# A change to a kernel

A Trainium2 kernel in raw Bass. Each change is traced through the code before it is run; then its result is given, and at the end why.

## The inputs

From the reference program:

~~~python
kernel_name = 'mk_adaln_ffn_d2_seqx_r2_0e5e32'
~~~

The reference program's inputs, by name, type and shape:

~~~text
x: float32 [32, 128, 1024]
itok_B_1_198: int32 [32]
itok_B_0_6: int32 [32]
L0_cond_weights: float32 [200, 128, 128]
L0_ffn_gate_w: float32 [64, 1024]
L0_ffn_wg: float32 [64, 1024, 384]
L0_ffn_wu: float32 [64, 1024, 384]
L0_ffn_wd: float32 [64, 384, 1024]
L1_cond_W: float32 [1024, 1024]
L1_cond_A: float32 [8, 16, 1024]
L1_cond_Bm: float32 [8, 1024, 16]
L1_cond_scalings: float32 [8]
L1_ffn_base_w: float32 [1024, 1024]
L1_ffn_base_b: float32 [1024]
L1_ffn_router_w: float32 [8, 1024]
L1_ffn_router_b: float32 [8]
L1_ffn_lora_A: float32 [8, 1024, 16]
L1_ffn_lora_B: float32 [8, 16, 1024]
~~~

## The kernel

This version passes the check below. Parts that the changes do not touch are left out, as marked.

~~~python
from contextlib import ExitStack
import concourse.bass as bass
from concourse import mybir
F32 = mybir.dt.float32
F32R = mybir.dt.float32r
BF16 = mybir.dt.bfloat16
I32 = mybir.dt.int32
ALU = mybir.AluOpType
ACT = mybir.ActivationFunctionType
AX_X = mybir.AxisListType.X
P = 128
NB = 32
D = 1024
E = 64
I = 384
CAP = 256
TOK = NB * P
NA = 8
R = 16
NX = D + NA + NA * R
# ... lines 21 to 24 left out
UN = 1536
NRAW = 4
# ... lines 27 to 36 stand in the diff
    def mark(self, ins):
        self.n += 1
        ins.then_inc(self.sem, 1)
        return self.n
    def link(self, ins):
        self.eng.wait_ge(self.sem, self.mark(ins))
def adaln_ffn_kernel(nc, x, cond, adap, w0, gate_w, wg, wu, wd, W, A, Bm, scal,
# ... lines 44 to 47 left out
    yd = nc.dram_tensor("yd", (TOK + P, D), F32, kind="Internal").ap()
    yd4 = yd.rearrange("t (f s) -> (t f) s", f=4)
    wdr = nc.dram_tensor("wdr", (TOK + P, E), F32, kind="Internal").ap()
    acc = nc.dram_tensor("accd", (TOK + P, D), F32, kind="Internal").ap()
# ... lines 52 to 55 left out
    with ExitStack() as ctx:
        def sb(name, shape, dt, stack=None):
            return (stack or ctx).enter_context(nc.sbuf_tensor(name, shape, dt))
        def sem(name):
            return ctx.enter_context(nc.semaphore(name))
        ps = ctx.enter_context(nc.psum_tensor("ps", [P, 8, 512], F32))
        def bank(b, a=0, z=512, p=P):
            return ps[0:p, b, a:z]
        ident = sb("ident", [P, P], F32)
# ... lines 65 to 67 left out
        slot = sb("slot", [P, 2], F32)
        dum = sb("dum", [P, 1], F32)
        pf = sb("pf", [P, 1], F32)
        t128 = sb("t128", [P, 2, E], F32)
        rowi = sb("rowi", [P, 2 * E], I32)
        toki = sb("toki", [P, 2 * E], I32)
# ... lines 74 to 77 left out
        f4 = sb("f4", [P, 2], F32)
# ... lines 79 to 81 left out
        raw = sb("raw", [P, NRAW, UN], F32, moe)
# ... lines 83 to 90 left out
        tokf = sb("tokf", [P, 4, 2], F32, moe)
# ... lines 92 to 94 left out
        sil = sb("sil", [P, CAP], F32, moe)
        prod = sb("prod", [P, CAP], F32, moe)
        G = sb("G", [P, 2, 2, P], F32, moe)
        Gj = sb("Gj", [P, 2, P], F32, moe)
        cnt = sb("cnt", [P, 2], F32, moe)
# ... lines 100 to 127 left out
        top8 = sb("m8", [P, 4, 8], F32, rt)
# ... lines 129 to 134 left out
        c0s = sb("c0s", [NB2, P + 2], BF16, rt)
        oh1 = sb("oh1", [NB2, CAP], BF16, rt)
        oh = sb("oh", [NB2, CAP], BF16, rt)
# ... lines 138 to 151 left out
        Xg = sb("Xg", [P, 2, 4, 256], F32, moe)
        XR = sb("XR", [P, 2, 4, 8, 32], F32, moe)
        XX = sb("XX", [P, 2, 8, 2 * CAP], F32R, moe)
# ... lines 155 to 165 left out
        BL = sb("BL", [P, 8, NX], F32R, pre)
        pre.close()
        def xin(i):
            n = i // 4
            if i % 4 < NS or n == NB // 4 - 1:
                return xt[:, i % 4, :]
            if n < 5:
                return xkA[:, n, :] if n < 2 else xkB[:, n - 2, :]
            return (xkC if n == 5 else xkD)[:, 0, :]
# ... lines 175 to 180 left out
        m8 = sb("m8a", [P, 2, NX], F32R)
# ... lines 182 to 185 left out
        xas = sb("xas", [P, P], F32)
# ... lines 187 to 190 left out
        z2 = sb("z2", [P, 14], F32)
# ... lines 192 to 211 left out
        def abank(f):
            return 3 + 4 * f
# ... lines 214 to 219 stand in the diff
        d_ts = [sem(f"d_ts{i}") for i in range(4)]
        d_wy = sem("d_wy")
        s_c0, s_oh, s_g0, s_rc = sem("s_c0"), sem("s_oh"), sem("s_g0"), sem("s_rc")
# ... lines 223 to 231 left out
        s_cte, s_cb, s_idx = sem("s_cte"), sem("s_cb"), sem("s_idx")
        d_raw = [sem(f"d_raw{i}") for i in range(NRAW)]
        s_H, s_L, s_up, s_dn = sem("s_H"), sem("s_L"), sem("s_up"), sem("s_dn")
        s_tq, s_f, s_c2, s_gs = sem("s_tq"), sem("s_f"), sem("s_c2"), sem("s_gs")
        s_hh, s_hl = sem("s_hh"), sem("s_hl")
        s_x0, s_h0 = sem("s_x0"), sem("s_h0")
        s_sl, s_hp, s_out, s_tok, s_wc = sem("s_sl"), sem("s_hp"), sem("s_out"), sem("s_tok"), sem("s_wc")
        d_g = [sem(f"d_g{i}") for i in range(2)]
        d_xg = [sem(f"d_xg{i}") for i in range(2)]
        d_wg = [sem(f"d_wg{i}") for i in range(2)]
        s_vt, s_vh, s_vl, s_i4, s_gwp = sem("s_vt"), sem("s_vh"), sem("s_vl"), sem("s_i4"), sem("s_gwp")
# ... lines 243 to 253 left out
        s_xh, s_xl = sem("s_xh"), sem("s_xl")
        s_xa, s_xat, s_xah, s_xal = sem("s_xa"), sem("s_xat"), sem("s_xah"), sem("s_xal")
# ... lines 256 to 264 stand in the diff
                pos[(k, e)] = len(units)
                units.append((k, e))
        for e in range(E):
            stream(["gA", "uA", "gB", "uB", "dA", "dB"] if e >= 2 else ["gA", "gB", "uA", "uB", "dA", "dB"], e)
        def unit_src(n):
            k, e = units[n]
            h = 0 if k[1] == "A" else 1
            if k[0] == "d":
                return wd[e].rearrange("(j p) h -> p j h", p=P)[:, :, h * 512:(h + 1) * 512]
            v = (wg if k[0] == "g" else wu)[e].rearrange("(p k) i -> p k i", k=8)
            return v[:, 4 * h:4 * h + 4, :]
# ... lines 276 to 281 stand in the diff
                eng.wait_ge(s_dn, 4 * (e + 1))
# ... lines 283 to 288 stand in the diff
            return 0 if j < 3 else 1 if j < 5 else 2
        def bcast(ap1, n):
# ... lines 291 to 293 left out
        def _(eng):
            def load_t(i):
                eng.dma_start(xin(i), x_r[i * P:(i + 1) * P, :]).then_inc(d_x[i % 4], 16)
# ... lines 297 to 303 left out
                eng.dma_start(scp[R * a:R * a + R, :],
                              scal[a:a + 1].rearrange("(a n) -> a n", a=1).to_broadcast([R, 1])).then_inc(d_bc, 16)
# ... lines 306 to 319 stand in the diff
                if i < NB:
                    if i >= 4:
                        eng.wait_ge(s_Y, 2 * (i - 3))
                        if i % 4 < NS:
                            eng.wait_ge(d_as[i % 4], 16 * (i // 4))
                    if i >= 3:
                        load_t(i)
                if i == NB - 1:
                    eng.wait_ge(s_zr, 1)
                    for dst in (yd, acc):
                        eng.dma_start(dst[TOK:TOK + P, :].rearrange("p (q s) -> p q s", q=4),
                                      zrow[:, :].unsqueeze(1).to_broadcast([P, 4, 256])).then_inc(d_z, 16)
                    eng.dma_start(wdr[TOK:TOK + P, :], zrow[:, 0:E]).then_inc(d_z, 16)
                    eng.dma_start(tab[E * NB:E * NB + 1, :], zrow[0:1, 0:P]).then_inc(d_z, 16)
                if i >= 1 and (i - 1) % 4 < NS:
# ... lines 335 to 357 stand in the diff
                        eng.dma_start(laR[:, :, e, :],
                                      lora_A[e].rearrange("(q p) r -> p q r", p=P)).then_inc(d_la, 16)
# ... lines 360 to 372 left out
            eng.wait_ge(s_L, len(units) - 2)
# ... lines 374 to 376 left out
            eng.wait_ge(s_L, len(units))
# ... lines 378 to 383 left out
            eng.dma_start(ar, A.rearrange("a r d -> (a r) d")).then_inc(d_ab, 16)
# ... lines 385 to 426 left out
            for t in range(4, NB + 6):
                if 6 <= t < NB + 5:
                    eng.wait_ge(s_fin, 2 * (t - 5))
                    eng.dma_start(out_r[(t - 6) * P:(t - 5) * P, :], osb[:, t % 3, :]).then_inc(d_o[t % 3], 16)
                if t < NB:
                    eng.dma_start(x1[:, t % 6, :], acc[t * P:(t + 1) * P, :]).then_inc(d_x1[t % 6], 16)
# ... lines 433 to 435 left out
            for n, g in enumerate((2, 0, 1)):
                a, z = CG[g][0], min(CG[g][1], D)
                eng.wait_ge(s_fin, 2 * t + 1 + n)
# ... lines 439 to 442 left out
        def _(eng):
            ch = Count(eng, s_pc)
# ... lines 445 to 457 left out
            for b in range(NB):
                if b >= 16:
                    eng.wait_ge(s_Y, 2 * (b - 15))
                eng.indirect_dma_start(wall[:, b % 16, :], None, w0_r,
                                       bass.IndirectOffsetOnAxis(ap=cidx[:, b:b + 1], axis=0))\
                   .then_inc(d_w[wgroup[b]], 16)
            ch.link(eng.memset(comp[:, :], 1.0))
            eng.affine_select(out=comp[:, :], in_=comp[:, :], compare_op=ALU.is_ge, fill=0.0,
                              base=-1, pattern=[[-1, P]], channel_multiplier=1)
# ... lines 467 to 498 stand in the diff
                    i = 2 * q + c
                    eng.indirect_dma_start(Xg[:, c, q, :], None, yd4,
                                           bass.IndirectOffsetOnAxis(ap=idx4[:, e % 4, i:i + 1], axis=0))\
                       .then_inc(d_xg[c], 16)
            def gather_w(e):
                if e >= 2:
                    eng.wait_ge(s_wc, e - 1)
                else:
                    eng.wait_ge(d_wy, 16 * NB // 4)
                for c in range(2):
                    eng.indirect_dma_start(Wg[:, e % 2, c, :], None, wdr,
                                           bass.IndirectOffsetOnAxis(ap=toki[:, c * E + e:c * E + e + 1], axis=0))\
                       .then_inc(d_wg[e % 2], 16)
            def scatter(e):
                if e >= 1:
                    eng.wait_ge(d_sc, 32 * e)
                else:
                    for s in range(2):
                        eng.wait_ge(d_ak[s], 16 * len(KEPT[s]))
                for c in range(2):
# ... lines 519 to 542 stand in the diff
                    gather_x(e + 2, 1)
                    gather_w(e + 2)
            eng.wait_ge(d_sc, 32 * E)
            def gather_a(t):
# ... lines 547 to 550 left out
                eng.indirect_dma_start(ats[:, t % 2, :], None, atd,
                                       bass.IndirectOffsetOnAxis(ap=aidx[:, t:t + 1], axis=0)).then_inc(d_ga[t % 2], 16)
            def gather_m(t):
                if t >= 2:
                    eng.wait_ge(s_k8, t - 1)
                eng.indirect_dma_start(m8[0:3 * R, t % 2, :].bitcast(F32), None, m8d,
                                       bass.IndirectOffsetOnAxis(ap=midx[0:3 * R, t:t + 1], axis=0))\
                   .then_inc(d_gm[t % 2], 16)
# ... lines 559 to 567 stand in the diff
            eng.wait_ge(d_bi, 32)
            def add_bias(t):
                eng.wait_ge(d_x1[t % 6], 16 * (t // 6 + 1))
                eng.tensor_tensor(x1[:, t % 6, :], x1[:, t % 6, :], bias[:, :], ALU.add).then_inc(s_pb, 1)
# ... lines 572 to 579 left out
        def _(eng):
# ... lines 581 to 637 left out
                           start=True, stop=True).then_inc(s_cum, 1)
            def direct_counts():
# ... lines 640 to 646 stand in the diff
                    mm = eng.matmul(ps[q, 1, P:P + E], macc[:, 0:NB, e], ones[:, 0:E], start=True, stop=True)
# ... lines 648 to 657 stand in the diff
                p, odd = divmod(i - 3, 2)
# ... lines 659 to 673 left out
            def keep_busy(n):
                for _ in range(n):
                    eng.matmul(bank(0, 0, P), ident[:, :], ident[:, :], start=True, stop=True)
            def turn_0():
                eng.wait_ge(s_yr, NB)
                direct_rows()
                keep_busy(8)
# ... lines 681 to 691 stand in the diff
                if e:
                    eng.wait_ge(s_vl, 2 * e + 2)
                for b in range(3):
# ... lines 695 to 697 left out
                    for g, kind in enumerate("gu"):
                        out = 2 * (n % 2) + g
                        for k in range(8):
                            u = pos[(kind + ("A" if k < 4 else "B"), e)]
                            if e == 0 and n == 0 and g == 0 and k % 4 == 0:
                                eng.wait_ge(s_vl, k // 4 + 1)
# ... lines 704 to 706 left out
                            wh, wl, xx = HR[:, s, o:o + P], LR[:, s, o:o + P], XX[:, e % 2, k, :]
                            if k == 0:
                                eng.matmul(bank(out), wh, xx, start=True, stop=False)
                                eng.matmul(bank(out, 0, CAP), wl, xx[:, 0:CAP], start=False, stop=False)
                            else:
# ... lines 712 to 718 stand in the diff
                    for o in range(4):
# ... lines 720 to 722 left out
                        s = (pos[("dA" if h == 0 else "dB", e)] + 2) % NHL
# ... lines 724 to 866 left out
        def _(eng):
# ... lines 868 to 901 left out
            def copy_c(q):
# ... lines 903 to 907 left out
                eng.activation(cb[:, q % 4, :], bank(6 + q % 2, P, 2 * P), ACT.Copy).then_inc(s_cte, 1)
# ... lines 909 to 912 left out
            def share(i):
                eng.wait_ge(s_rc, i + 1)
                eng.activation(wy[:, i, :], wm[:, i % 4, :], ACT.Copy, scale=rc[:, i % 4:i % 4 + 1]).then_inc(s_wy, 1)
# ... lines 916 to 921 left out
            eng.activation(gHL[:, :, 0:E], bank(4).rearrange("p (k e) -> p k e", k=8), ACT.Copy).then_inc(s_gh, 1)
            for i in range(NB + 8):
# ... lines 924 to 943 left out
                if 10 <= i < NB + 3 and (i - 10) % 4 == 0:
# ... lines 945 to 951 stand in the diff
                    eng.wait_ge(d_ak[1], 16 * len(KEPT[1]))
                if n >= NHL:
                    wait_retired(eng, n - NHL)
# ... lines 955 to 982 stand in the diff
                eng.wait_ge(s_up, n + 1)
                if n:
                    eng.wait_ge(s_hp, n)
                b0 = 2 * (n % 2)
                eng.activation(gu[:, :, :], ps[:, b0:b0 + 2, CAP:2 * CAP], ACT.Copy).then_inc(s_c2, 1)
            def silu(n):
                eng.wait_ge(s_gs, n + 1)
                eng.activation(sil[:, :], gu[:, 0, :], ACT.Silu).then_inc(s_sl, 1)
            def high_h(n):
                e, b = divmod(n, 3)
                eng.wait_ge(s_hp, n + 1)
                if e:
                    eng.wait_ge(s_dn, 4 * e)
                eng.activation(hH[:, b, :], prod[:, :], ACT.Copy).then_inc(s_hh, 1)
            def result(e, c, h):
                if e:
                    eng.wait_ge(d_sc, 32 * e)
                eng.wait_ge(s_wc, e + 1)
                eng.wait_ge(s_dn, 4 * e + 2 * c + h + 1)
                eng.activation(ot[:, c, h * 512:(h + 1) * 512], bank(4 + 2 * c + h), ACT.Copy,
                               scale=wcol[:, c * E + e:c * E + e + 1]).then_inc(s_out, 1)
            def high_w(j):
# ... lines 1005 to 1012 left out
                eng.activation(WH[:, j % 2, :, :], src, ACT.Copy).then_inc(s_wh, 1)
            def high_b(n):
# ... lines 1015 to 1018 left out
                else:
                    f, j = divmod(n - 1, 8)
                    eng.activation(BH[:, 4 * f:4 * f + 4, j * P:(j + 1) * P],
# ... lines 1022 to 1097 stand in the diff
                silu(3 * e + 1)
                high_h(3 * e + 1)
                if e + 1 < E:
                    split("uA", e + 1)
# ... lines 1102 to 1121 left out
            def high_m(j):
# ... lines 1123 to 1136 left out
                eng.activation(MH[:, k, 784 + R:NX + R], bank(b0 + 2, 0, NX - 784), ACT.Copy).then_inc(s_mh, 1)
            def high_t():
                for f in range(2):
                    eng.wait_ge(s_at, f + 1)
                    eng.activation(MH[:, 6, 0:D].rearrange("p (a k r) -> p k a r", a=NA, k=8)[:, 4 * f:4 * f + 4],
                                   bank(abank(f)).rearrange("p (k a r) -> p k a r", k=4, a=NA), ACT.Copy).then_inc(s_ath, 1)
# ... lines 1143 to 1185 left out
            eng.activation(lbH[:, :], lb, ACT.Copy).then_inc(s_lbh, 1)
# ... lines 1187 to 1201 left out
        def _(eng):
            ch = Count(eng, s_dv)
# ... lines 1204 to 1212 left out
            eng.tensor_scalar(cidx[:, :], condi[:, :], float(P), pf[:, 0:1], ALU.mult, ALU.add).then_inc(s_cidx, 1)
# ... lines 1214 to 1220 left out
            eng.tensor_tensor(gHL[:, :, E:2 * E], bank(4).rearrange("p (k e) -> p k e", k=8),
                              gHL[:, :, 0:E].bitcast(F32), ALU.subtract).then_inc(s_gl, 1)
            eng.wait_ge(d_bc, 16 * 9)
            eng.tensor_scalar(aidx[:, :], adi[:, :], float(P), pf[:, 0:1], ALU.mult, ALU.add)
            eng.tensor_scalar(pq[:, 0:1], pf[:, 0:1], float(R), float(P - R), ALU.is_ge, ALU.mult)
            ch.link(eng.tensor_scalar(pq[:, 1:2], pf[:, 0:1], float(2 * R), float(P - R), ALU.is_ge, ALU.mult))
# ... lines 1227 to 1233 stand in the diff
            def evac_q(i):
                if i >= NY:
                    eng.wait_ge(d_ys[i % NY], 16 * (i // NY))
                    eng.wait_ge(s_T, 2 * (i - NY) + 2)
# ... lines 1238 to 1240 left out
            def low_y(i, f):
# ... lines 1242 to 1244 left out
                eng.tensor_tensor(yTL[a], bank(2 + f).rearrange("p (k t) -> p k t", k=4), yTH[a].bitcast(F32),
                                  ALU.subtract).then_inc(s_yl, 1)
# ... lines 1247 to 1269 left out
            def weigh(i):
                b = i % 4
                eng.wait_ge(s_e, i + 1)
                if i >= 4:
                    eng.wait_ge(s_wy, i - 3)
                seen["w", i] = ch.mark(eng.scalar_tensor_tensor(
                    wm[:, b, :], zr[:, b, :], MARK, eb[:, b, :], ALU.is_ge, ALU.mult, accum_out=sm[:, b:b + 1]))
            def invert(i):
                eng.wait_ge(s_dv, seen["w", i])
                b = i % 4
                eng.reciprocal(rc[:, b:b + 1], sm[:, b:b + 1]).then_inc(s_rc, 1)
# ... lines 1281 to 1344 left out
            def direct_token(e):
                if e == 0:
                    for s in range(NY):
# ... lines 1348 to 1360 stand in the diff
                                  ALU.add).then_inc(s_tok, 2)
            def table_rows():
                eng.wait_ge(s_cb, NB // 2)
                ch.link(eng.tensor_tensor(tsum[:, :, :], tacc[:, :, 0:E], tacc[:, :, E:2 * E], ALU.add))
                eng.tensor_scalar(t128[:, :, :], tsum[:, :, :], float(P), None, ALU.mult)
                ch.link(eng.tensor_tensor(rowi[:, :].rearrange("p (c e) -> p c e", c=2), tsum[:, :, :], e32[:, :, :],
                                          ALU.add))
                eng.engine_nop().then_inc(s_idx, 1)
# ... lines 1369 to 1377 stand in the diff
                if n == 5:
                    eng.wait_ge(d_ak[0], 16 * len(KEPT[0]))
                if n == 6:
# ... lines 1381 to 1412 stand in the diff
                eng.tensor_tensor(gu[:, :, :], ps[:, b0:b0 + 2, 0:CAP], gu[:, :, :], ALU.add).then_inc(s_gs, 1)
            def product(n):
                eng.wait_ge(s_sl, n + 1)
                if n:
                    eng.wait_ge(s_hh, n)
                eng.tensor_tensor(prod[:, :], sil[:, :], gu[:, 1, :], ALU.mult).then_inc(s_hp, 1)
            def low_h(n):
                eng.wait_ge(s_hh, n + 1)
# ... lines 1421 to 1427 stand in the diff
                    seen["t", e] = ch.mark(ins)
            def token(e):
                eng.wait_ge(s_dv, seen["t", e])
                for c in range(2):
                    n = ch.mark(eng.tensor_scalar(tokf[:, e % 4, c:c + 1], t128[:, c, e:e + 1], cnt[:, c:c + 1],
                                                  dum[:, 0:1], ALU.add, ALU.min))
                eng.wait_ge(s_dv, n)
                eng.tensor_copy(toki[:, :].rearrange("p (c e) -> p c e", c=2)[:, :, e], tokf[:, e % 4, :])\
                   .then_inc(s_tok, 2)
            def column(e):
                eng.wait_ge(d_wg[e % 2], 32 * (e // 2 + 1))
                eng.tensor_copy(wcol[:, :].rearrange("p (c e) -> p c e", c=2)[:, :, e], Wg[:, e % 2, :, e])\
# ... lines 1440 to 1531 stand in the diff
                    if e + 2 < E:
                        index(e + 2)
                    low_x(e + 1, 0)
                    low_x(e + 1, 1)
# ... lines 1536 to 1553 left out
                if e == E - 1:
                    eng.wait_ge(s_up, 3 * E)
                    eng.wait_ge(s_bh, 1)
                    eng.tensor_tensor(BL[:, :, D + NA:NX], laR[:, :, :, :].rearrange("p q a r -> p q (a r)"),
                                      BH[:, :, D + NA:NX].bitcast(F32), ALU.subtract).then_inc(s_bl, 1)
# ... lines 1559 to 1563 left out
            for n in range(17):
                eng.wait_ge(s_bh, n + 2)
                if n == 0:
                    ins = eng.tensor_tensor(BL[:, :, D:D + NA], bank(0, 0, 64).rearrange("p (q a) -> p q a", q=8),
                                            BH[:, :, D:D + NA].bitcast(F32), ALU.subtract)
                else:
                    f, j = divmod(n - 1, 8)
                    a = (slice(None), slice(4 * f, 4 * f + 4), slice(j * P, (j + 1) * P))
                    ins = eng.tensor_tensor(BL[a], bank(n % 4).rearrange("p (q n) -> p q n", q=4),
                                            BH[a].bitcast(F32), ALU.subtract)
                ins.then_inc(s_bl, 1)
# ... lines 1575 to 1577 left out
            def low_m(j):
# ... lines 1579 to 1589 left out
                eng.tensor_tensor(ML[:, k, 784 + R:NX + R], bank(b0 + 2, 0, NX - 784),
                                  MH[:, k, 784 + R:NX + R].bitcast(F32), ALU.subtract).then_inc(s_ml, 1)
# ... lines 1592 to 1597 left out
            def low_t():
                for f in range(2):
                    eng.wait_ge(s_ath, f + 1)
                    a = (slice(None), slice(4 * f, 4 * f + 4))
                    eng.tensor_tensor(ML[:, 6, 0:D].rearrange("p (a k r) -> p k a r", a=NA, k=8)[a],
                                      bank(abank(f)).rearrange("p (k a r) -> p k a r", k=4, a=NA),
                                      MH[:, 6, 0:D].rearrange("p (a k r) -> p k a r", a=NA, k=8)[a].bitcast(F32),
                                      ALU.subtract).then_inc(s_atl, 1)
            def low_r(t):
# ... lines 1607 to 1609 left out
                eng.tensor_tensor(xtl(t).rearrange("p j (q t) -> p q j t", q=4), xr(t),
                                  xth(t).rearrange("p j (q t) -> p q j t", q=4).bitcast(F32),
                                  ALU.subtract).then_inc(s_xl, 1)
            eng.wait_ge(s_dn, 4 * E)
            low_w(1)
            for j in range(9):
# ... lines 1616 to 1620 left out
                low_m(j)
                if j + 2 < 9:
# ... lines 1623 to 1634 stand in the diff
                                bank(b2, o, o + R).unsqueeze(1).to_broadcast([P, 3, R])).then_inc(s_xa, 1)
            def low_a(t):
                eng.wait_ge(s_xah, t + 1)
                eng.tensor_tensor(xaS[2 * R:3 * R, :], ps[2 * R:3 * R, 6, 0:P], xaS[2 * R:3 * R, :].bitcast(F32),
                                  ALU.subtract).then_inc(s_xal, 1)
            def gate_of(t):
                b2, o = lbank(t) + 2, D - XA[0] + R * (1 - t % 2)
# ... lines 1642 to 1648 stand in the diff
                    eng.wait_ge(s_e2, t)
                ch.link(eng.tensor_scalar(z2[:, 0:NA], lg2[:, :], mx2[:, 0:1], ZMIN, ALU.subtract, ALU.max))
                eng.engine_nop().then_inc(s_z2, 1)
                ch.link(eng.max(t8[:, :], z2[:, :]))
# ... lines 1653 to 1660 left out
                eng.tensor_tensor(mg[:, :].rearrange("p (a r) -> p a r", a=NA),
                                  bank(b2, o + NA, o + NA + P).rearrange("p (a r) -> p a r", a=NA),
                                  gate[:, :].unsqueeze(2).to_broadcast([P, NA, R]), ALU.mult).then_inc(s_mg, 1)
# ... lines 1664 to 1667 left out
            def final(t):
                b0, s, o = lbank(t), t % 6, R * (1 - t % 2)
                eng.wait_ge(s_lo, t + 1)
                eng.wait_ge(s_pb, t + 1)
                if t >= 3:
                    eng.wait_ge(d_o[t % 3], 16 * (t // 3))
                eng.tensor_tensor(osb[:, t % 3, 0:784].rearrange("p (g n) -> p g n", g=2), ps[:, b0:b0 + 2, 0:392],
                                  x1[:, s, 0:784].rearrange("p (g n) -> p g n", g=2), ALU.add).then_inc(s_fin, 1)
                eng.tensor_tensor(osb[:, t % 3, 784:D], bank(b0 + 2, o, o + D - 784), x1[:, s, 784:D],
                                  ALU.add).then_inc(s_fin, 1)
            def final_last():
                t = NB - 1
                b0, s, o = lbank(t), t % 6, R * (1 - t % 2)
                eng.wait_ge(s_pb, t + 1)
                eng.wait_ge(d_o[t % 3], 16 * (t // 3))
                for n, g in enumerate((2, 0, 1)):
# ... lines 1684 to 1686 left out
                    eng.wait_ge(s_lo, t + 1 + n)
                    eng.tensor_tensor(osb[:, t % 3, a:z], bank(b0 + g, i, i + z - a), x1[:, s, a:z], ALU.add)\
                       .then_inc(s_fin, 1)
# ... lines 1690 to 1734 left out
~~~

## The check

Each version is built for the chip and then run in the instruction-level simulator with its race detector on. The run must end, and the outputs must be finite and agree with the reference within bounds. A version can fail by a data race, a semaphore race, a deadlock, NaN or inf, wrong values, a read of memory that it has not written, or a refusal by the build. The simulator fills memory that was never written with NaN and refuses most reads of bytes that still belong to an earlier tile.

## Change 1, to the kernel above

~~~diff
--- before.py
+++ after.py
@@ -27,10 +27,11 @@
 NHL = 8
 NY = 4
 NS = 3
-KEPT = ((5, 6, 7), (0, 1, 2, 3, 4))
+KEPT = ((5, 6), (0, 1, 2, 3, 4))
 ZMIN = -87.8
 MARK = 3.0e38
-NB2 = 2 * NB
+NDIR = 3
+NB2 = NDIR * NB
 class Count:
     def __init__(self, eng, sem):
         self.eng, self.sem, self.n = eng, sem, 0
@@ -214,6 +215,8 @@
         d_small, d_bc, d_gw, d_la = sem("d_small"), sem("d_bc"), sem("d_gw"), sem("d_la")
         d_z = sem("d_z")
         d_ak = [sem(f"d_ak{i}") for i in range(2)]
+        d_al = sem("d_al")
+        d_xr = [sem(f"d_xr{i}") for i in range(2)]
         d_x = [sem(f"d_x{i}") for i in range(4)]
         d_as = [sem(f"d_as{i}") for i in range(NS)]
         d_ys = [sem(f"d_ys{i}") for i in range(NY)]
@@ -256,9 +259,8 @@
         d_at, d_m8, s_xc, s_k8 = sem("d_at"), sem("d_m8"), sem("s_xc"), sem("s_k8")
         d_ga = [sem(f"d_ga{i}") for i in range(2)]
         d_gm = [sem(f"d_gm{i}") for i in range(2)]
-        s_mz, s_xz = sem("s_mz"), sem("s_xz")
         s_mm, s_z2, s_e2, s_mg, s_mt, s_mth, s_mtl = [sem(n) for n in ("s_mm", "s_z2", "s_e2", "s_mg", "s_mt", "s_mth", "s_mtl")]
-        s_lo, s_fin, s_pb, s_pad = sem("s_lo"), sem("s_fin"), sem("s_pb"), sem("s_pad")
+        s_lo, s_fin, s_pb = sem("s_lo"), sem("s_fin"), sem("s_pb")
         units, pos = [], {}
         def stream(kinds, e):
             for k in kinds:
@@ -276,6 +278,8 @@
         def unit_dst(n):
             j = 3 if units[n][0][0] == "d" else 4
             return raw[:, n % NRAW, :].rearrange("p (j c) -> p j c", j=j)
+        def parted(n):
+            return units[n][1] < 2 and units[n][0][0] != "d"
         def wait_retired(eng, n):
             k, e = units[n]
             if k[0] == "d":
@@ -283,6 +287,11 @@
             else:
                 eng.wait_ge(s_up, 3 * (e + 1))
         XB = [0, 1, 4, 5, 3]
+        def whole(e, c):
+            return Xg[:, c, :, :].rearrange("p q s -> p (q s)") if e == 0 else \
+                XR[:, c, :, :, :].rearrange("p q j t -> p (q j t)")
+        def spot(e, c):
+            return (2 + e, c * (P + 2)) if e < 2 else (2 + c, 2 * (P + 2))
         def base(j):
             return xbA[:, j, :] if j < 3 else x1[:, XB[j - 3], :]
         def base_group(j):
@@ -306,14 +315,12 @@
             def load_unit(n):
                 if n >= NRAW:
                     eng.wait_ge(s_L, n - NRAW + 1)
-                if n < NRAW:
-                    k = units[n][0]
-                    v = (wg if k[0] == "g" else wu)[0].rearrange("(f a h j) i -> j h a f i", f=4, a=32, h=2)
-                    f0 = 0 if k[1] == "A" else 2
-                    d = raw[:, n, :].rearrange("p (f h i) -> p h f i", f=2, h=2)
+                k, e = units[n]
+                if parted(n):
+                    v = (wg if k[0] == "g" else wu)[e].rearrange("(f a h j) i -> h j a f i", f=4, a=32, h=2)
+                    d = raw[:, n % NRAW, :].rearrange("p (f i) -> p f i", f=4)
                     for j in range(4):
-                        for h in range(2):
-                            eng.dma_start(d[32 * j:32 * j + 32, h], v[j, h, :, f0:f0 + 2]).then_inc(d_raw[n], 16)
+                        eng.dma_start(d[32 * j:32 * j + 32], v[0 if k[1] == "A" else 1, j]).then_inc(d_raw[n % NRAW], 16)
                 else:
                     eng.dma_start(unit_dst(n), unit_src(n)).then_inc(d_raw[n % NRAW], 16)
             for i in range(NB + 1):
@@ -335,23 +342,24 @@
                     j = i - 1
                     eng.wait_ge(d_x[j % 4], 16 * (j // 4 + 1))
                     eng.dma_start(acc[j * P:(j + 1) * P, :], xt[:, j % 4, :]).then_inc(d_as[j % 4], 16)
-            def store_kept(n):
+            def store_kept(n, done):
                 i = 4 * n + NS
                 eng.wait_ge(d_x[NS], 16 * (n + 1))
-                eng.dma_start(acc[i * P:(i + 1) * P, :], xin(i)).then_inc(d_ak[0 if n in KEPT[0] else 1], 16)
+                eng.dma_start(acc[i * P:(i + 1) * P, :], xin(i)).then_inc(done, 16)
             for n in range(len(units)):
                 if n < NRAW:
                     i = NB - NRAW - 3 + n
                     eng.wait_ge(d_ys[i % NY], 16 * (i // NY + 1))
                 if n == NRAW:
-                    eng.wait_ge(d_xg[0], 16)
-                    eng.wait_ge(d_xg[1], 16)
-                    for k in KEPT[0]:
-                        store_kept(k)
+                    store_kept(NB // 4 - 1, d_al)
+                    for g in range(2):
+                        for k in KEPT[g]:
+                            store_kept(k, d_ak[g])
+                    for c in range(2):
+                        eng.wait_ge(d_xg[c], 16)
+                    for c in range(2):
+                        eng.wait_ge(d_xr[c], 16)
                 load_unit(n)
-                if n == NRAW + 1:
-                    for k in KEPT[1]:
-                        store_kept(k)
                 if n >= 100 and n % 4 == 0 and n < 100 + 4 * NA:
                     e = (n - 100) // 4
                     with nc.allow_non_contiguous_dma(reason="64-byte rows"):
@@ -467,32 +475,35 @@
             eng.iota(srow[:, :], [[1, CAP]], base=0, channel_multiplier=0,
                      allow_small_or_imprecise_dtypes=True).then_inc(s_cst, 1)
             def gather_tab(e):
-                if e == 2:
+                if e == NDIR:
                     for s in range(4):
                         eng.wait_ge(d_ts[s], 16 * (NB // 4))
                     eng.wait_ge(s_idx, 1)
-                if e >= 4:
+                if e >= NDIR + 2:
                     eng.wait_ge(s_tok, 2 * (e - 1))
                 for c in range(2):
                     eng.indirect_dma_start(G[:, e % 2, c, :], None, tab,
                                            bass.IndirectOffsetOnAxis(ap=rowi[:, c * E + e:c * E + e + 1], axis=0))\
                        .then_inc(d_g[e % 2], 16)
-            def gather_rows():
-                eng.wait_ge(d_z, 16 * 4)
-                for s in range(NY):
-                    eng.wait_ge(d_ys[s], 16 * len(range(s, NB, NY)))
-                for s in range(NS):
-                    eng.wait_ge(d_as[s], 16 * (NB // 4))
-                eng.wait_ge(s_tok, 2)
+            def gather_rows(e):
+                if e == 0:
+                    eng.wait_ge(d_z, 16 * 4)
+                    for s in range(NY):
+                        eng.wait_ge(d_ys[s], 16 * len(range(s, NB, NY)))
+                    for s in range(NS):
+                        eng.wait_ge(d_as[s], 16 * (NB // 4))
+                eng.wait_ge(s_tok, 2 * (e + 1))
                 for c in range(2):
-                    eng.indirect_dma_start(Xg[:, c, :, :].rearrange("p q s -> p (q s)"), None, yd,
-                                           bass.IndirectOffsetOnAxis(ap=toki[:, c * E:c * E + 1], axis=0))\
-                       .then_inc(d_xg[c], 16)
+                    if e == 1 and c == 1:
+                        eng.wait_ge(d_al, 16)
+                    eng.indirect_dma_start(whole(e, c), None, yd,
+                                           bass.IndirectOffsetOnAxis(ap=toki[:, c * E + e:c * E + e + 1], axis=0))\
+                       .then_inc((d_xr if e else d_xg)[c], 16)
             def gather_x(e, c):
                 if c == 0:
-                    eng.wait_ge(s_i4, e)
-                if e >= 2:
-                    eng.wait_ge(s_vt, 2 * (e - 2) + c + 1)
+                    eng.wait_ge(s_i4, e - 1)
+                if e >= 3:
+                    eng.wait_ge(s_vt, 2 * (e - 3) + c + 1)
                 else:
                     eng.wait_ge(s_x0, 2 * c + 2)
                 for q in range(4):
@@ -519,24 +530,18 @@
                     eng.wait_ge(s_out, 4 * e + 2 * c + 2)
                     eng.indirect_dma_start(acc, bass.IndirectOffsetOnAxis(ap=toki[:, c * E + e:c * E + e + 1], axis=0),
                                            ot[:, c, :], None, compute_op=ALU.add).then_inc(d_sc, 16)
-            gather_rows()
-            gather_x(1, 0)
-            gather_tab(2)
-            gather_x(1, 1)
+            gather_rows(0)
+            gather_rows(1)
+            gather_x(2, 0)
+            gather_x(2, 1)
             gather_tab(3)
             gather_w(0)
-            gather_x(2, 0)
-            gather_x(2, 1)
             gather_w(1)
-            gather_tab(4)
-            scatter(0)
-            gather_x(3, 0)
-            gather_x(3, 1)
-            gather_w(2)
-            gather_w(3)
-            for e in range(2, E + 1):
+            for e in range(1, E + 1):
                 if e < E - 3:
                     gather_tab(e + 3)
+                if e == 1:
+                    gather_w(2)
                 scatter(e - 1)
                 if e + 2 < E:
                     gather_x(e + 2, 0)
@@ -559,9 +564,7 @@
             gather_a(0)
             gather_a(1)
             eng.wait_ge(s_m, 9)
-            eng.memset(xas[:, :], 0.0).then_inc(s_xz, 1)
-            eng.memset(m8[:, :, :].bitcast(F32), 0.0).then_inc(s_mz, 1)
-            eng.wait_ge(s_mz, 1)
+            ch.link(eng.memset(m8[:, :, :].bitcast(F32), 0.0))
             eng.wait_ge(d_m8, 48)
             gather_m(0)
             gather_m(1)
@@ -640,7 +643,7 @@
                 eng.wait_ge(s_cst, 2)
                 eng.wait_ge(s_yq, NB)
                 eng.wait_ge(s_mask, 2 * NB)
-                for e in range(2):
+                for e in range(NDIR):
                     q = slice(e * NB, (e + 1) * NB)
                     eng.matmul(ps[q, 1, 0:P], macc[:, 1:NB + 1, e], tri[:, :], start=True, stop=False)
                     eng.matmul(ps[q, 1, 0:P], macc[:, 0:NB, e], comp[:, :], start=False, stop=True)
@@ -648,10 +651,11 @@
                 mm.then_inc(s_c0, 1)
             def direct_rows():
                 eng.wait_ge(s_oh, 1)
-                for e in range(2):
+                for e in range(NDIR):
                     q = slice(e * NB, (e + 1) * NB)
                     for c in range(2):
-                        mm = eng.matmul(bank(2 + e, c * CAP, c * CAP + P + 2), oh[q, c * P:(c + 1) * P], c0s[q, :],
+                        b, a = spot(e, c)
+                        mm = eng.matmul(bank(b, a, a + P + 2), oh[q, c * P:(c + 1) * P], c0s[q, :],
                                         start=True, stop=True)
                     mm.then_inc(s_g0, 1)
             for i in range(NB + 6):
@@ -681,11 +685,14 @@
                 eng.wait_ge(s_tok, 2)
                 keep_busy(16)
                 eng.wait_ge(s_cte, NB // 2)
+                turn_rows(0)
+            def turn_rows(e):
                 for c in range(2):
-                    v = Xg[:, c, :, :].rearrange("p q s -> p (q s)")
-                    eng.wait_ge(d_xg[c], 16)
+                    v = whole(e, c)
+                    eng.wait_ge((d_xr if e else d_xg)[c], 16)
                     for k in range(8):
-                        mm = eng.transpose(bank(4 + 2 * c + k // 4, (k % 4) * P, (k % 4 + 1) * P), v[:, k * P:(k + 1) * P], ident[:, :])
+                        i = 2 * (k % 4) + k // 4
+                        mm = eng.transpose(bank(4 + 2 * c + k // 4, (k % 4) * P, (k % 4 + 1) * P), v[:, i * P:(i + 1) * P], ident[:, :])
                         if k % 4 == 3:
                             mm.then_inc(s_x0, 1)
             def up(e):
@@ -712,7 +719,11 @@
                                 eng.matmul(bank(out, 0, CAP), wl, xx[:, 0:CAP], start=False, stop=False)
                                 mm = eng.matmul(bank(out), wh, xx, start=False, stop=(k == 7))
                     mm.then_inc(s_up, 1)
+                    if n == 0:
+                        turn_rows(1)
             def down(e):
+                if e == 0:
+                    eng.wait_ge(s_vl, 4)
                 eng.wait_ge(s_L, pos[("dB", e)] + 1)
                 for j in range(3):
                     eng.wait_ge(s_hl, 3 * e + j + 1)
@@ -945,7 +956,7 @@
                     store_w(i - 7)
             def split(k, e):
                 n = pos[(k, e)]
-                eng.wait_ge(d_raw[n % NRAW], 16 * (n // NRAW + 8))
+                eng.wait_ge(d_raw[n % NRAW], 16 * (n // NRAW + 1 + 3 * len([m for m in range(n % NRAW, n + 1, NRAW) if parted(m)])))
                 if n == 5:
                     eng.wait_ge(d_ak[0], 16 * len(KEPT[0]))
                 if n == 6:
@@ -955,28 +966,28 @@
                 eng.activation(HR[:, (n + 2) % NHL, :], raw[:, n % NRAW, :], ACT.Copy).then_inc(s_H, 1)
             def spread(e):
                 eng.wait_ge(s_tok, 2 * e + 2)
-                if e >= 5:
-                    eng.wait_ge(s_i4, e - 4)
+                if e >= 6:
+                    eng.wait_ge(s_i4, e - 5)
                 for q in range(4):
                     eng.activation(tq[0:32, e % 4, q, :], tokf[32 * q:32 * q + 32, e % 4, :], ACT.Copy)\
                        .then_inc(s_tq, 1)
-                eng.wait_ge(s_tq, 4 * e)
+                eng.wait_ge(s_tq, 4 * (e - 1))
                 for f in range(1, 4):
                     eng.activation(tq[32 * f:32 * f + 32, e % 4, :, :], tq[0:32, e % 4, :, :], ACT.Copy)\
                        .then_inc(s_f, 1)
-            def high_0(g, c):
+            def high_0(e, g, c):
                 n = 2 * c + g
-                eng.wait_ge(s_x0, n + 1)
-                eng.activation(XX[:, 0, 4 * g:4 * g + 4, c * P:(c + 1) * P],
-                               bank(4 + n).rearrange("p (j t) -> p j t", j=4), ACT.Copy).then_inc(s_h0, 1)
-            def high_x(e, c):
-                eng.wait_ge(s_vt, 2 * (e - 1) + c + 1)
-                if e == 1 and c == 0:
+                if e == 1 and n == 0:
                     eng.wait_ge(d_wy, 16 * NB // 4)
                     for s in range(4):
                         eng.wait_ge(d_ts[s], 16 * (NB // 4))
-                if e >= 2:
-                    eng.wait_ge(s_up, 3 * (e - 1))
+                    eng.wait_ge(s_idx, 1)
+                eng.wait_ge(s_x0, 4 * e + n + 1)
+                eng.activation(XX[:, e, 4 * g:4 * g + 4, c * P:(c + 1) * P],
+                               bank(4 + n).rearrange("p (j t) -> p j t", j=4), ACT.Copy).then_inc(s_h0, 1)
+            def high_x(e, c):
+                eng.wait_ge(s_vt, 2 * (e - 2) + c + 1)
+                eng.wait_ge(s_up, 3 * (e - 1))
                 eng.activation(XX[:, e % 2, :, c * P:(c + 1) * P].rearrange("p j (q t) -> p q j t", q=4), XR[:, c, :, :, :],
                                ACT.Copy).then_inc(s_vh, 1)
             def copy_2(n):
@@ -1022,76 +1033,45 @@
                                    bank(n % 4).rearrange("p (q n) -> p q n", q=4), ACT.Copy).then_inc(s_bh, 1)
             split("gA", 0)
             split("gB", 0)
+            split("uA", 0)
+            spread(2)
+            for g in range(2):
+                for c in range(2):
+                    high_0(0, g, c)
+            split("uB", 0)
             for i in range(NB - 4, NB):
                 share(i)
             store_w(NB - 1)
-            split("uA", 0)
-            spread(1)
+            eng.activation(sil[:, 0:1], pf[:, 0:1], ACT.Silu)
+            copy_2(0)
+            silu(0)
+            split("dA", 0)
+            high_h(0)
             for g in range(2):
                 for c in range(2):
-                    high_0(g, c)
-            split("uB", 0)
-            eng.activation(sil[:, 0:1], pf[:, 0:1], ACT.Silu)
-            copy_2(0)
-            split("dA", 0)
-            silu(0)
-            high_h(0)
+                    high_0(1, g, c)
             split("dB", 0)
             copy_2(1)
-            high_x(1, 0)
             silu(1)
             high_h(1)
+            split("gA", 1)
             copy_2(2)
-            spread(2)
             silu(2)
             high_h(2)
-            split("gA", 1)
-            high_x(1, 1)
-            for k in ("gB", "uA", "uB"):
+            for k in ("gB", "uA", "uB", "dA"):
                 split(k, 1)
-            for o in range(4):
-                result(0, o // 2, o % 2)
-            split("dA", 1)
-            copy_2(3)
-            spread(3)
-            silu(3)
-            high_h(3)
-            split("dB", 1)
-            copy_2(4)
-            split("gA", 2)
-            silu(4)
-            high_h(4)
-            copy_2(5)
-            high_x(2, 0)
-            silu(5)
-            high_x(2, 1)
-            high_h(5)
-            for k in ("uA", "gB", "uB", "dA"):
-                split(k, 2)
-            for e in range(2, E):
+            for e in range(1, E):
                 if e < E - 2:
                     spread(e + 2)
-                if e == 2:
-                    copy_2(6)
-                    result(1, 0, 0)
-                    silu(6)
-                    result(1, 0, 1)
-                    result(1, 1, 0)
-                    high_h(6)
-                    result(1, 1, 1)
-                    high_x(3, 0)
-                    split("dB", 2)
-                    high_x(3, 1)
-                else:
-                    for o in range(4):
-                        result(e - 1, o // 2, o % 2)
-                    if e < E - 1:
-                        high_x(e + 1, 0)
-                        high_x(e + 1, 1)
-                    split("dB", e)
-                    copy_2(3 * e)
-                    silu(3 * e)
-                    high_h(3 * e)
+                for o in range(4):
+                    result(e - 1, o // 2, o % 2)
+                if e < E - 1:
+                    high_x(e + 1, 0)
+                    high_x(e + 1, 1)
+                split("dB", e)
+                copy_2(3 * e)
+                silu(3 * e)
+                high_h(3 * e)
                 if e + 1 < E:
                     split("gA", e + 1)
                 copy_2(3 * e + 1)
@@ -1227,7 +1207,7 @@
             ch.link(eng.tensor_tensor(pq[:, 2:3], pq[:, 0:1], pq[:, 1:2], ALU.add))
             ch.link(eng.tensor_tensor(pq[:, 3:4], pq[:, 2:3], pf[:, 0:1], ALU.add))
             eng.tensor_scalar(midx[:, :], adi[:, :], float(R), pq[:, 3:4], ALU.mult, ALU.add)
-            for e in range(2):
+            for e in range(NDIR):
                 q = slice(e * NB, (e + 1) * NB)
                 for c in range(P, P + 2):
                     eng.tensor_scalar(c0s[q, c:c + 1], pf[q, 0:1], float(P), float(-(e + 1) * TOK), ALU.mult, ALU.add)
@@ -1348,13 +1328,13 @@
                         eng.wait_ge(d_ys[s], 16 * (NB // NY))
                 eng.wait_ge(s_g0, e + 1)
                 for c in range(2):
-                    a = c * CAP
-                    ins = eng.tensor_scalar(Gj[:, c, :], bank(2 + e, a, a + P), slot[:, c:c + 1], None,
+                    b, a = spot(e, c)
+                    ins = eng.tensor_scalar(Gj[:, c, :], bank(b, a, a + P), slot[:, c:c + 1], None,
                                             ALU.is_le, ALU.add, accum_out=cnt[:, c:c + 1])
                 ch.link(ins)
                 for c in range(2):
-                    a = c * CAP + P
-                    ins = eng.tensor_scalar(tokf[:, e, c:c + 1], bank(2 + e, a, a + 1), cnt[:, c:c + 1],
+                    b, a = spot(e, c)
+                    ins = eng.tensor_scalar(tokf[:, e, c:c + 1], bank(b, a + P, a + P + 1), cnt[:, c:c + 1],
                                             slot[:, 0:1], ALU.add, ALU.min)
                 ch.link(ins)
                 eng.tensor_scalar(toki[:, :].rearrange("p (c e) -> p c e", c=2)[:, :, e], tokf[:, e, :], float(TOK), None,
@@ -1369,9 +1349,6 @@
             direct_slots()
             direct_token(0)
             direct_token(1)
-            for i in range(NB - 4, NB):
-                weigh(i)
-                invert(i)
             def split(k, e):
                 n = pos[(k, e)]
                 eng.wait_ge(s_H, n + 1)
@@ -1381,32 +1358,33 @@
                     eng.wait_ge(d_ak[1], 16 * len(KEPT[1]))
                 eng.tensor_tensor(LR[:, (n + 2) % NHL, :], raw[:, n % NRAW, :], HR[:, (n + 2) % NHL, :].bitcast(F32),
                                   ALU.subtract).then_inc(s_L, 1)
-            def low_0(g, c):
+            def low_0(e, g, c):
                 n = 2 * c + g
-                eng.wait_ge(s_h0, 2 * g + c + 1)
+                eng.wait_ge(s_h0, 4 * e + 2 * g + c + 1)
                 lo, hi = CAP + c * P, c * P
-                mm = eng.tensor_tensor(XX[:, 0, 4 * g:4 * g + 4, lo:lo + P],
+                mm = eng.tensor_tensor(XX[:, e, 4 * g:4 * g + 4, lo:lo + P],
                                        bank(4 + n).rearrange("p (j t) -> p j t", j=4),
-                                       XX[:, 0, 4 * g:4 * g + 4, hi:hi + P].bitcast(F32), ALU.subtract)
+                                       XX[:, e, 4 * g:4 * g + 4, hi:hi + P].bitcast(F32), ALU.subtract)
                 if c == 1:
                     mm.then_inc(s_vl, 1)
             def turn_x(e, c):
-                eng.wait_ge(d_xg[c], 64 * e + 16)
-                if e == 1 and c == 0:
-                    eng.wait_ge(d_ak[0], 16 * len(KEPT[0]))
-                eng.wait_ge(s_vl, 2 * (e - 1) + c + 1)
+                eng.wait_ge(d_xg[c], 64 * (e - 1) + 16)
+                if e == 2:
+                    eng.wait_ge(s_x0, 4 + 2 * c + 2)
+                else:
+                    eng.wait_ge(s_vl, 2 * (e - 1) + c + 1)
                 eng.transpose(XR[:, c, :, :, :].rearrange("p q j t -> p (q j t)"),
                               Xg[:, c, :, :].rearrange("p q s -> p (q s)")).then_inc(s_vt, 1)
             def low_x(e, c):
-                eng.wait_ge(s_vh, 2 * (e - 1) + c + 1)
+                eng.wait_ge(s_vh, 2 * (e - 2) + c + 1)
                 lo, hi = CAP + c * P, c * P
                 eng.tensor_tensor(XX[:, e % 2, :, lo:lo + P].rearrange("p j (q t) -> p q j t", q=4), XR[:, c, :, :, :],
                                   XX[:, e % 2, :, hi:hi + P].rearrange("p j (q t) -> p q j t", q=4).bitcast(F32),
                                   ALU.subtract).then_inc(s_vl, 1)
             def index(e):
-                eng.wait_ge(s_f, 3 * e)
+                eng.wait_ge(s_f, 3 * (e - 1))
                 eng.tensor_scalar(idx4[:, e % 4, :], tq[:, e % 4, :, :].rearrange("p q c -> p (q c)"), 4.0,
-                                  f4[:, 1:2] if e == 1 else f4[:, 0:1], ALU.mult, ALU.add).then_inc(s_i4, 1)
+                                  f4[:, 1:2] if e < NDIR else f4[:, 0:1], ALU.mult, ALU.add).then_inc(s_i4, 1)
             def join(n):
                 b0 = 2 * (n % 2)
                 eng.wait_ge(s_c2, n + 1)
@@ -1421,7 +1399,7 @@
                 eng.tensor_tensor(hL[:, n % 3, :], prod[:, :], hH[:, n % 3, :].bitcast(F32), ALU.subtract)\
                    .then_inc(s_hl, 1)
             def count(e):
-                eng.wait_ge(d_g[e % 2], 32 * (e // 2))
+                eng.wait_ge(d_g[e % 2], 32 * ((e - NDIR) // 2 + 1))
                 for c in range(2):
                     ins = eng.tensor_scalar(Gj[:, c, :], G[:, e % 2, c, :], slot[:, c:c + 1], None,
                                             ALU.is_le, ALU.add, accum_out=cnt[:, c:c + 1])
@@ -1440,92 +1418,48 @@
                    .then_inc(s_wc, 1)
             split("gA", 0)
             split("gB", 0)
+            direct_token(2)
             split("uA", 0)
-            index(1)
+            index(2)
             for g in range(2):
                 for c in range(2):
-                    low_0(g, c)
+                    low_0(0, g, c)
             split("uB", 0)
+            for i in range(NB - 4, NB):
+                weigh(i)
+                invert(i)
             tiles(NB // 2 - 3)
             tiles(NB // 2 - 2)
             tiles(NB // 2 - 1)
             table_rows()
             join(0)
             product(0)
+            split("dA", 0)
             low_h(0)
-            turn_x(1, 0)
-            split("dA", 0)
+            for g in range(2):
+                for c in range(2):
+                    low_0(1, g, c)
             join(1)
             split("dB", 0)
             product(1)
-            count(2)
             low_h(1)
-            token(2)
+            count(3)
+            split("gA", 1)
+            token(3)
             join(2)
-            low_x(1, 0)
             product(2)
-            turn_x(1, 1)
             low_h(2)
-            index(2)
-            split("gA", 1)
-            low_x(1, 1)
             column(0)
-            for k in ("gB", "uA", "uB"):
+            column(1)
+            for k in ("gB", "uA", "uB", "dA"):
                 split(k, 1)
-            count(3)
-            token(3)
-            join(3)
-            split("dA", 1)
-            product(3)
-            low_h(3)
-            index(3)
-            split("dB", 1)
-            join(4)
-            split("gA", 2)
-            product(4)
-            turn_x(2, 0)
-            low_h(4)
-            turn_x(2, 1)
-            join(5)
-            low_x(2, 0)
-            product(5)
-            low_x(2, 1)
-            low_h(5)
-            column(1)
-            for k in ("uA", "gB", "uB"):
-                split(k, 2)
-            count(4)
-            token(4)
-            split("dA", 2)
-            join(6)
-            turn_x(3, 0)
-            product(6)
-            low_h(6)
-            turn_x(3, 1)
-            index(4)
-            low_x(3, 0)
-            split("dB", 2)
-            join(7)
-            count(5)
-            product(7)
-            token(5)
-            low_h(7)
-            low_x(3, 1)
-            column(2)
-            column(3)
-            split("gA", 3)
-            join(8)
-            product(8)
-            low_h(8)
-            for k in ("uA", "gB", "uB", "dA"):
-                split(k, 3)
             def low_w(j):
                 k = ORD[j]
                 eng.wait_ge(s_wh, j + 1)
                 src = wr(k) if k < 8 else bmR[:, :, :, :].rearrange("p q a r -> p q (a r)")
                 eng.tensor_tensor(WL[:, j % 2, :, :], src, WH[:, j % 2, :, :].bitcast(F32), ALU.subtract)\
                    .then_inc(s_wl, 1)
-            for e in range(3, E):
+            for e in range(1, E):
                 if e < E - 1:
                     turn_x(e + 1, 0)
                     turn_x(e + 1, 1)
@@ -1623,12 +1557,11 @@
                     low_w(j + 2)
                 if j == 2:
                     low_t()
-            eng.memset(z2[:, 8:14], 1e30).then_inc(s_pad, 1)
+            eng.memset(xas[:, :], 0.0)
+            ch.link(eng.memset(z2[:, 8:14], 1e30))
             def copy_3(t):
                 eng.wait_ge(s_mm, t + 1)
-                if t == 0:
-                    eng.wait_ge(s_xz, 1)
-                else:
+                if t:
                     eng.wait_ge(s_xat, t)
                 b2, o = lbank(t) + 2, 0 if t % 2 == 0 else 392 - R
                 eng.tensor_copy(xas[:, 0:3 * R].rearrange("p (h r) -> p h r", h=3),
@@ -1642,7 +1575,6 @@
                 eng.wait_ge(s_k8, t + 1)
                 if t == 0:
                     eng.wait_ge(d_bi, 32)
-                    eng.wait_ge(s_pad, 1)
                 ch.link(eng.tensor_tensor(lg2[:, :], bank(b2, o, o + NA), rb[:, :], ALU.add))
                 ch.link(eng.tensor_reduce(mx2[:, :], lg2[:, :], AX_X, ALU.max))
                 if t:
~~~

### Trace

1. The diff, in order.
   - KEPT[0] loses 7, and `NDIR = 3` gives NB2 = 96.
   - New `d_al` and `d_xr`; `s_mz`, `s_xz` and `s_pad` go.
   - `parted`, `whole` and `spot` are added.
   - Weight loads for e<2 become four DMAs each, and kept stores move before unit 4.
   - Pool gathers whole rows for e=0 and 1, and `gather_x` starts at 2.
   - Final memsets change engine.
   - PE runs three direct experts in banks 1, 2 and 3, plus `turn_rows(1)`, with a new k order.
   - ACT and DVE renumber `s_tq`, `s_f`, `s_i4`, `s_h0`, `s_vh`, `s_vt` and `d_g`, and their loops start at e=1.

2. Do the `d_raw` thresholds match? The order is gA,gB,uA,uB,dA,dB for e=0 (units 0-5) and e=1 (6-11). Parted units are 0-3 and 6-9.
   - Slot 0 receives 4 DMAs (unit 0), 1 (unit 4) and 4 (unit 8). The split of 8 waits 16*(2+1+3*2)=144, which is nine DMAs.
   - Slot 2, unit 6: 16*(1+1+6)=128, from 4+4. Unit 10 waits 144.
   - `load_unit` waits on `s_L`, so a slot has no later load in flight. The counts agree.

3. Does the new weight row order match the transposed rows?
   - The load puts hidden row 256f+8a+4h+j at partition 32j+a, chunk k=4h+f.
   - For e>=2, `XR` holds `yd` column 256f+32k+r where the weight is hidden row 8p+k=256f+8r+k, so `yd` column 256f+32m+r is hidden 256f+8r+m.
   - `turn_rows` takes column 128i+p with i=2*(k%4)+k//4, that is 256f+128h+32j+a, so m=4h+j and hidden is 256f+8a+4h+j. They match.
   - Shapes are [32,4,384] on both sides, and 4*384 = UN.

4. Is the third direct expert legal and right?
   - `direct_counts` uses partitions 64:96 of bank 1; starts 0, 32 and 64 are tile positions named in the Trainium skill's TensorE page.
   - `c0s` for e=2: pf 64..95 times 128 minus 12288 gives -4096..-128, the range of e=0, and multiples of 128 in it are exact in bf16. `toki` adds TOK, and `f4[:,1:2]` serves e=2 by the same offset.
   - `spot(2,c)` gives columns 260..390 of bank 2+c, within 512.

5. Can PE write bank 2 for e=2 while DVE reads bank 2 for e=0? `direct_rows` increments `s_g0` after each expert, and `direct_token(0)` waits only `s_g0` 1. The later matmul `bank(2,260,390)` has no wait on DVE. Columns differ, so no byte is touched by both. By the Trainium skill's PSUM page, however, collisions go by bank and quadrant, so an overlap in time would be an error. `direct_token(0)` first waits for all `d_ys`, including the last row store, whose DMA has about 2 µs of fixed cost, while the six 130-column matmuls are short. Nothing printed makes that a semaphore order. The place stays open as a possible conflict, not a certain one.

6. Can up(0) overwrite banks 2 and 3 before `direct_token(2)` reads them? Round n=1 uses them. Round n=0 with g=1 first needs the uA split, and DVE performs that after `direct_token(2)`, whose links wait for its reads. That closes it.

7. Does `turn_rows(1)` trample banks 4-7? It follows round n=0, which waits `s_vl` 1 and 2; all four `low_0(0,..)` precede the second increment. `down(0)` now waits `s_vl` 4, so the second set is also drained. `XX[:,1]` is complete before up(1), which waits 2*1+2=4.

8. Does the kept-store change lose an ordering? `store_kept(7, d_al)` reads xt slot 3. Pool waits `d_al` before gathering `XR[:,1]`, and `d_as` for the other xt slots before any gather. `scatter(0)` comes later on Pool, so it too follows `d_al`. The splits of units 5 and 6 keep their waits, now for 2 and 5 stores. The allocation lines that would show aliasing with xkC or xkD are left out.

9. Deadlock around unit 4? Sync issues all kept stores before it waits `d_xg` and `d_xr`, and Pool's `d_al` wait needs only those stores. `gather_rows(1)` waits `s_tok` 4, produced by `direct_token(1)` before DVE's first split. `gather_x(2,0)` needs `s_i4` 1 from `index(2)`, which needs `s_f` 3 from `spread(2)`, which needs `s_tok` 6 from `direct_token(2)`; every producer depends on units 0-2 only. No cycle.

10. Renumbered counts.
    - `turn_x(2)` waits `d_xg` 80 (16+64) and `s_x0` 6 or 8, the last PE reads of `XR[:,c]`.
    - `gather_x(3)` waits `s_vt` 1 and 2.
    - `low_x(2,0)` makes `s_vl` 5; `turn_x(3,0)` waits 5; up(2) waits 6.
    - `count(3)`, `count(4)`, `count(5)`: 32, 32, 64 on `d_g`, since slot 0 is first used by e=4.
    - `gather_tab(5)` waits `s_tok` 8, so `count(3)` is done with slot 1.
    - `spread(6)` waits `s_i4` 1, `index(2)`, the earlier user of tq slot 2.
    - A last trip: `turn_x(63,1)` waits `d_xg` 64*62+16=3984, the sum of one row gather and 62 quarter sets.

11. Do the loops hand over correctly at e=1? The preamble does index 2, count and token 3, columns 0 and 1, joins 0-2 and splits through dA of expert 1. Relative to e=1 this is where the old preamble stood relative to e=3 (index 4, count 5, columns through 3, joins through 8). `high_x(2)` waits `s_up` 3 before reusing `XX[:,0]`. `gather_w(2)` waits `s_wc` 1 and `gather_w(3)` waits 2, both given before the loop. Split of unit 12 retires unit 4 through `s_dn` 4, after down(0). The omitted loop lines are not decided here.

12. Final memsets: `xas` and `z2` are now written by DVE after `low_m`, and the linked `z2` memset completes before `copy_3`; the strict FIFO stated for VectorE puts the `xas` memset first. PE reads `xas` only after `s_xa`. `m8` stays on Pool with a completion wait, then its gathers.

13. Weighing: layouts, counts and queue order close. The riskiest new access is the e=2 matmul into bank 2 beside `direct_token(0)`, separated only by DVE's `d_ys` wait and by disjoint columns. It is possible rather than certain, and no other fault was found. The forecast is a pass, with a PSUM bank conflict as the main alternative.

Verdict before the run: it passes the check (chance of passing: 66 in 100).

### Result

The version failed with a data race.

~~~text
PsumBankConflict: PSUM bank conflict (core 0): PE WRITE(ps) and the earlier PE WRITE(ps) both use PSUM bank 2, partitions 0-31, and nothing orders them: the earlier instruction is PE instruction #675 and engine PE is only synchronized with PE instructions through #670. PSUM collision: two Tensor Engine matmuls from different row tiles (stationary operands at SBUF partitions 0 and 64, tiling mode 32x128) write the same PSUM bank quadrant (partitions 0-127 and 0-127) without ordering. The PE array runs different row tiles of one tiling mode concurrently; on trn2 this is NRT error 1004 (PSUM_COLLISION) at 4 or more fp32 columns per matmul and silently wrong sums at 1-2 columns.
Prior Instruction I-6035 :  PE Matmult out=[dt.float32@ps_set+1154:[[4096, 128], [1, 130]]] in=[dt.bfloat16@c0s_set:[[130, 32], [1, 130]], dt.bfloat16@oh_set+128:[[256, 32], [1, 128]]] start_tensor_calc=True stop_tensor_calc=True tile_size=(32, 128) tile_position=(0, 0)  update:S[s_g0]++1
Current Instruction I-6038 :  PE Matmult out=[dt.float32@ps_set+1284:[[4096, 128], [1, 130]]] in=[dt.bfloat16@c0s_set+8320:[[130, 32], [1, 130]], dt.bfloat16@oh_set+16384:[[256, 32], [1, 128]]] start_tensor_calc=True stop_tensor_calc=True tile_size=(32, 128) tile_position=(64, 0) 
~~~

## Trying a fix

The message names two PE writes of bank 2. `ps_set+1154` is 2*512+130, the block of e=0, c=1, from row tile 0; `ps_set+1284` is 2*512+260, the block of e=2, c=0, from row tile 64. Step 5 asked only about PE against DVE. The change's third expert and `spot(2,c)` set it off: bank 2 gets row tiles 0 and 64, bank 3 gets 32 and 64, with queue order alone between them. PE must wait for two `s_g0` increments before e=2. That leaves step 5's place: `direct_token(0)` and `direct_token(1)` may read banks 2 and 3 while PE writes e=2, so they must wait for all `NDIR` increments. A move to bank 1 would cure both, but its other users stand in left-out lines.

~~~diff
--- before.py
+++ after.py
@@ -654,4 +654,6 @@
                 for e in range(NDIR):
                     q = slice(e * NB, (e + 1) * NB)
+                    if e >= 2:
+                        eng.wait_ge(s_g0, e)
                     for c in range(2):
                         b, a = spot(e, c)
@@ -1327,5 +1329,5 @@
                     for s in range(NY):
                         eng.wait_ge(d_ys[s], 16 * (NB // NY))
-                eng.wait_ge(s_g0, e + 1)
+                eng.wait_ge(s_g0, NDIR)
                 for c in range(2):
                     b, a = spot(e, c)
~~~

Both earlier row tiles have completed when PE passes `s_g0` 2, and DVE reads only after the third increment, so banks 2 and 3 have one user at a time. No deadlock arises: `direct_rows` waits on no token, and its first two increments come before its own wait. PE's next writes to these banks stay behind `direct_token(2)`. The main risk is a second fault that this early stop hid, in the renumbered counts or in aliases of left-out allocations. Chance of passing: 77 in 100.

The patched version passed the check.

The run confirms the cure: `s_g0` 2 keeps e=2 behind the other row tiles in banks 2 and 3; the patched version was not run on a chip. PE now waits before e=2, and `direct_token(0)` waits for all three experts. The DVE hunk was not tested alone. "its other users stand in left-out lines" is not wholly true of bank 1: `direct_counts` and `up` are printed.

## Why change 1 failed

The deciding rule is in the Trainium skill's PSUM page: different row tiles may not write one bank quadrant at once, and disjoint columns do not help. Before the change, `bank(2 + e, ...)` gave each row tile its own bank.

The PSUM page records error 1004 at 4 or more columns; these matmuls have 130. How far they overlap on a chip was not run.

The trace in hindsight. Step 5 stopped short. It asked only "Can PE write bank 2 for e=2 while DVE reads bank 2 for e=0?" and did not ask whether two matmuls of PE itself can collide. Step 4 had checked the partition starts 0, 32 and 64, but only as legal tile positions of `direct_counts`; it never set the slices `oh[q, ...]` and `c0s[q, :]` in `direct_rows` beside the bank from `spot`. Tabulating e, row tile and bank (0: bank 2; 32: bank 3; 64: banks 2 and 3) would have shown the clash before the run.

Step 13's "no other fault was found" therefore fell. Step 1 was also loose, though not about this fault: of the weight units with e<2 only the gate and up units become four DMAs each, and of the final memsets only that of `xas` changes engine. The PE-against-DVE suspicion of step 5 was left possible, and the message does not report it. In the patched version `direct_token` waits for `NDIR` increments of `s_g0`, so its reads come after every matmul of `direct_rows`.

To carry over. When a change adds row-tiled matmuls or moves their outputs, list row tile, tiling mode, PSUM bank and output quadrants for every matmul in the group: writes from different row tiles of one tiling mode into one quadrant of one bank need an ordering, and disjoint columns do not help.
